# A change to a kernel

A Trainium2 kernel in Tile. Each change is traced through the code before it is run; then its result is given, and at the end why.

## The inputs

From the reference program:

~~~python
kernel_name = 'mk_gnn_ffn_d1_gnn_r8_071fa7'
~~~

The reference program's inputs, by name, type and shape:

~~~text
x: float32 [6250, 256]
src: int32 [100000]
dst: int32 [100000]
edge_attr_96: float32 [100000, 96]
L0_gnn_u: float32 [8, 64]
L0_gnn_W1: float32 [608, 1024]
L0_gnn_b1: float32 [1024]
L0_gnn_W2: float32 [1024, 256]
L0_gnn_b2: float32 [256]
L0_ffn_gate_w: float32 [256, 16]
L0_ffn_gate_b: float32 [16]
L0_ffn_w1: float32 [16, 256, 512]
L0_ffn_b1: float32 [16, 512]
L0_ffn_w2: float32 [16, 512, 256]
L0_ffn_b2: float32 [16, 256]
L0_ffn_gamma: float32 [256]
L0_ffn_beta: float32 [256]
~~~

## The kernel

This version passes the check below. Parts that the changes do not touch are left out, as marked.

~~~python
from contextlib import ExitStack
import concourse.bass as bass
import concourse.tile as tile
from concourse import mybir
from concourse.bass import IndirectOffsetOnAxis, ds
from concourse.masks import make_identity
from concourse._compat import with_exitstack
F32 = mybir.dt.float32
BF16 = mybir.dt.bfloat16
I32 = mybir.dt.int32
U32 = mybir.dt.uint32
AF = mybir.ActivationFunctionType
# ... lines 13 to 16 left out
P = 125
PA = 80
RR = 8
GW = 2
# ... lines 21 to 24 left out
JS = 3
# ... lines 26 to 31 left out
SLOTS = 12
# ... lines 33 to 55 left out
):
    nc = tc.nc
    N, D = x.shape
    E, EF = edge.shape
# ... lines 60 to 64 left out
    EP = P * RR
# ... lines 66 to 81 left out
    assert N == NT * P and E == EJ * P and ER % (E // 100) == 0 and sum(BT) == NT and GW + sum(GR) == NG and sum(IB) == NG
# ... lines 83 to 85 left out
    assert WE % (2 * WB) == 0 and WB * EF <= 512 and N0 == 2 and GW == 2 and WE <= RR * JS and P * GRP[GW - 1][0] <= EP * JR[0] <= ER // 2 and all(i == 1 for i in IB[:GW])
# ... lines 87 to 117 left out
    before = const.tile([128, 128], F32, name="before")
# ... lines 119 to 144 left out
    keep = [di_p.tile([P, RR, j], F32, name="keep%d" % c) for c, j in enumerate(JR)]
    bar = [di_p.tile([P, RR, j], F32, name="bar%d" % c) for c, j in enumerate(JR)]
    kall = di_p.tile([P, len(JR), RR], F32, name="kall")
    rawp = edges.enter_context(tc.tile_pool(name="raw", bufs=2, side="right"))
    chunks = []
    for c, j in enumerate(JR):
        k = -(-j // JS)
        cut = [j * i // k for i in range(k + 1)]
        chunks += [(c, cut[i], cut[i + 1] - cut[i]) for i in reversed(range(k))]
    raws = {}
    def load_edges(i):
        c, s, n = chunks[i]
        e0, J = REG[c]
        raw = rawp.tile([P, RR, JS, EF], F32, name="raw")
        src = edge[e0:e0 + EP * J].rearrange("(p r j) f -> p r j f", p=P, j=J)
        for o, i_ in halves(raw[:, :, :n], src[:, :, s:s + n]):
            nc.sync.dma_start(o.rearrange("p r j f -> p r (j f)"), i_.rearrange("p r j f -> p r (j f)"))
        raws[i] = raw
    rwp = edges.enter_context(tc.tile_pool(name="rw", bufs=2, side="right"))
    ix = edges.enter_context(tc.tile_pool(name="ix", bufs=1, side="right"))
# ... lines 165 to 175 left out
    pTp = banks.enter_context(tc.tile_pool(name="pT", bufs=1, space=PSUM))
# ... lines 177 to 183 left out
    early = rwp.tile([P, RR, JS, 2 * EF], F32, name="rw").rearrange("p r j f -> p (r j f)")
# ... lines 185 to 189 left out
    dis = [ix.tile([P, RR * J + 1], I32, name="di%d" % c) for c, (e0, J) in enumerate(REG)]
# ... lines 191 to 196 left out
    def load_ids(c):
        e0, J = REG[c]
        L, di = RR * J, dis[c]
# ... lines 200 to 204 left out
    def mark_runs(c):
        J = JR[c]
        L, di = RR * J, dis[c]
# ... lines 208 to 212 left out
    def limits():
        nc.vector.tensor_scalar(low, part_i[:100], float(ER // L100), float(P * GRP[GW - 1][0]), op0=OP.is_equal, op1=OP.mult)
        nc.vector.memset(limit, 2.0 * N)
        at_p = ix.tile([100, 1], F32, name="at_p")
        for c in range(len(JR) - 1):
            lo, q = P * GRP[GW + sum(GR[:c + 1]) - 1][0], REG[c][0] // L100 - 1
# ... lines 219 to 221 left out
    def check_order():
        L = L100
        nc.vector.tensor_tensor(viol[:, 0, :], ids100[:, 0:L], ids100[:, 1:L + 1], op=OP.is_gt)
        nc.vector.tensor_tensor(viol[:, 1, :], ids100[:, 0:L], ids100[:, WE:L + WE], op=OP.is_equal)
        nc.vector.scalar_tensor_tensor(viol[:, 1, :], ids100[:, 0:L], float(P * GRP[GW - 1][0]), viol[:, 1, :],
                                       op0=OP.is_ge, op1=OP.mult)
    def check_fit():
        L = L100
        red = ix.tile([100, 3], F32, name="red")
        nc.vector.tensor_reduce(red[:, 0:1], viol.rearrange("p h k -> p (h k)"), AX.X, OP.max)
        nc.vector.tensor_tensor(red[:, 1:2], ids100[:, L - 1:L], limit, op=OP.is_ge)
        nc.vector.tensor_tensor(red[:, 2:3], ids100[:, 0:1], low, op=OP.is_lt)
        ps_v = eps.tile([P, 3], F32, name="ps")
        nc.tensor.matmul(ps_v, ones[:100, :P], red, start=True, stop=True)
        bad = ix.tile([P, 1], F32, name="bad")
        nc.vector.tensor_reduce(bad, ps_v, AX.X, OP.add)
        nc.vector.tensor_scalar(misfit, bad[0:1, :], 1.0, None, op0=OP.min)
        nc.vector.tensor_scalar(shift, bad[0:1, :], 1.0, float(EP * JR[0]), op0=OP.min, op1=OP.mult)
        nc.vector.tensor_scalar(nf, bad, 0.0, None, op0=OP.is_equal)
# ... lines 241 to 250 left out
    def steps():
        for i, (c, s, n) in enumerate(chunks):
# ... lines 253 to 256 left out
            raw, prev = raws.pop(i), prevs.pop(c, None)
            rw = rwp.tile([P, RR, JS, 2 * EF], F32, name="rw")
            bcast = [P, RR, EF]
            for j in reversed(range(n)):
                x_j, su, mx = raw[:, :, j, :], rw[:, :, j, 0:EF], rw[:, :, j, EF:]
# ... lines 262 to 291 left out
        parts, of = [], 0
# ... lines 293 to 298 left out
        for cost, whole, end in steps():
# ... lines 300 to 313 left out
    def chain_runs(c):
        prev = prevs.pop(c)
        ct = chp.tile([P, RR, 2 * EF], F32, name="ct")
        kb, kp, kb2 = (chp.tile([P, RR], F32, name=nm) for nm in ("kbar", "kp", "kbar2"))
        def over_runs():
# ... lines 319 to 323 left out
            run = tuple(a[:, RR - 1, :] for a in prev)
            for h in range(2):
                nc.scalar.copy(ct[:, RR - 1, h * EF:(h + 1) * EF], run[h])
            for r in reversed(range(RR - 1)):
# ... lines 328 to 361 left out
        def to_runs():
            tmp = chp.tile([P, RR, EF], F32, name="tmp")
            for h, k, o0, o1 in ((0, kp, OP.mult, OP.add), (1, kb2, OP.min, OP.max)):
                cs = ct[:, :, h * EF:(h + 1) * EF]
                nc.vector.tensor_tensor(tmp, over_runs.pc[:, None, h * EF:(h + 1) * EF].to_broadcast([P, RR, EF]),
                                        k[:, :, None].to_broadcast([P, RR, EF]), op=o0)
# ... lines 368 to 397 left out
        nc.vector.tensor_scalar(before, row_i, part_i, None, op0=OP.is_gt)
# ... lines 399 to 401 left out
    def node_cols(b):
        g0 = sum(IB[:b])
        return GRP[g0 + IB[b] - 1][0], GRP[g0][1]
    def find_block(t):
        junk = ix.tile([P, NBK], BF16, name="junk")
        nc.scalar.activation(junk, b1r, AF.Sign, scale=-1.0, bias=nhalf[:, t:t + 1], accum_out=acc1[:, t:t + 1])
    def take_blocks(a, z):
# ... lines 409 to 412 left out
        for t in reversed(range(a, z)):
# ... lines 414 to 417 left out
    def find_edge(t):
        junk = ix.tile([P, NBK], BF16, name="junk")
        nc.scalar.activation(junk[:, :KB], gbs_.pop(t), AF.Sign, scale=-1.0, bias=nhalf[:, t:t + 1],
                             accum_out=acc2[:, t:t + 1])
    ends = {}
    def bounds(b):
        a, z = node_cols(b)
        n = z - a
        cols = slice(a, z)
        nc.vector.tensor_scalar(rp[:, cols], acc2[:, cols], float(KB), 0.5, op0=OP.add, op1=OP.mult)
        nc.vector.scalar_tensor_tensor(rp[:, cols], blk_f[:, cols], float(KB), rp[:, cols], op0=OP.mult, op1=OP.add)
        ends[b] = ps_e = pGp.tile([P, GS * NE], F32, name="pg")
        nc.tensor.matmul(ps_e[:, :n], sh, rp[:, cols], start=True, stop=False)
        nc.tensor.matmul(ps_e[:, :n], wrap, rp[:, a + 1:z + 1], start=False, stop=True)
    def counts(b):
        a, z = node_cols(b)
        cols = slice(a, z)
        cnt = ix.tile([P, GS * max(IB)], F32, name="cnt")[:, 0:z - a]
        nc.vector.tensor_sub(cnt, ends[b], rp[:, cols])
        nc.vector.scalar_tensor_tensor(cnt, cnt, nf, cnt_f[:, cols], op0=OP.mult, op1=OP.add)
        nc.vector.tensor_scalar(ne_n[:, cols], cnt, 1.0, None, op0=OP.min)
        nc.vector.tensor_scalar(rc_n[:, cols], cnt, 1.0, None, op0=OP.max)
        nc.vector.reciprocal(rc_n[:, cols], rc_n[:, cols])
        if b < GW:
            nc.vector.tensor_scalar(nw[:, a - W0:z - W0], ne_n[:, cols], nf, None, op0=OP.mult)
    W0 = GRP[GW - 1][0]
# ... lines 444 to 447 left out
    def index_windows(g):
        a, z = GRP[g]
        n = z - a
        def tmp(name):
            return ix.tile([P, GS * max(IB)], F32, name=name)[:, 0:n]
        end, at_f, thr = tmp("end"), tmp("f"), tmp("m")
        nc.vector.tensor_copy(end, ends[g][:, :n])
        ends[g] = end
        nc.vector.tensor_scalar(at_f, end, float(-WE), 0.0, op0=OP.add, op1=OP.max)
        nc.vector.tensor_scalar(win_i[:, a - W0:z - W0], at_f, float(EF), None, op0=OP.mult)
        nc.vector.tensor_sub(thr, rp[:, a:z], at_f)
        G[g]["mk"] = mk = ix.tile([P, GS, 2, WE], F32, name="mk", bufs=2)
        nc.vector.tensor_tensor(mk[:, :n, 0], row_i[:P, None, 0:WE].to_broadcast([P, n, WE]),
                                thr[:, :, None].to_broadcast([P, n, WE]), op=OP.is_ge)
        nc.vector.tensor_scalar(mk[:, :n, 1], mk[:, :n, 0], 2.0, -1.0, op0=OP.mult, op1=OP.add)
        nc.vector.tensor_scalar(mk[:, :n, 1], mk[:, :n, 1], BIG, None, op0=OP.mult)
        G[g]["at"] = ld.tile([P, GS, 128 * (KC - DC + 1)], F32, name="at")
    def take_window(g, i, w):
        j = GRP[g][0] - W0 + i
        nc.gpsimd.indirect_dma_start(out=w.rearrange("p k f -> p (k f)"), out_offset=None, in_=flat,
                                     in_offset=IndirectOffsetOnAxis(ap=win_i[:, j:j + 1], axis=0))
        G[g].setdefault("win", []).append(w)
# ... lines 470 to 495 left out
        nc.vector.tensor_reduce(G[g]["at"][:, i, 0:EF], G[g]["pw"][i].rearrange("p (k f) -> p f k", f=EF), AX.X, OP.add)
# ... lines 497 to 509 left out
    def mean_window(g, i):
        t = GRP[g][0] + i
        mean(G[g]["at"][:, i, :], rc_n[:, t:t + 1])
    def index_nodes(b):
        a, z = node_cols(b)
# ... lines 515 to 519 left out
        end = tmp("end")
# ... lines 521 to 559 left out
    def stats_x(g, half):
        a, z = GRP[g]
        n, xt = z - a, G[g]["xt"]
        if half == 0:
            G[g]["mv"] = sm.tile([P, GS, 2], F32, name="mva")
        for i in range(n)[half * 2:half * 2 + 2]:
            bs = sm.tile([P, 6], F32, name="bsa")
            nc.vector.bn_stats(bs, xt[:, i, :])
            nc.vector.bn_aggr(G[g]["mv"][:, i, :], bs)
    def root_x(g):
        n = GRP[g][1] - GRP[g][0]
        G[g]["rs"] = rs = sm.tile([P, GS], F32, name="rsa")
        nc.scalar.activation(rs[:, :n], G[g]["mv"][:, :n, 1], AF.Sqrt, bias=eps_t)
    def scale_x(g):
        n = GRP[g][1] - GRP[g][0]
        rs, mv = G[g]["rs"], G[g]["mv"]
        G[g]["nb"], G[g]["rs1"] = nb, rs1 = sm.tile([P, GS], F32, name="nba"), sm.tile([P, GS], F32, name="rs1")
        nc.vector.reciprocal(rs[:, :n], rs[:, :n])
        nc.vector.scalar_tensor_tensor(nb[:, :n], mv[:, :n, 0], -1.0, rs[:, :n], op0=OP.mult, op1=OP.mult)
        nc.vector.tensor_scalar(rs1[:, :n], rs[:, :n], 1.0, None, op0=OP.add)
    def norm_x(g):
        n = GRP[g][1] - GRP[g][0]
        G[g]["xn"] = xn = wk.tile([P, GS, D], F32, name="xn", bufs=1)
        for i in range(n):
            nc.scalar.activation(xn[:, i, :], G[g]["xt"][:, i, :], AF.Identity, scale=G[g]["rs"][:, i:i + 1],
                                 bias=G[g]["nb"][:, i:i + 1])
# ... lines 586 to 595 left out
            G[g]["at"] = ld.tile([P, GS, 128 * (KC - DC + 1)], F32, name="at")
# ... lines 597 to 619 left out
        pT = pTp.tile([128, GS * P], F32, name="pT")
# ... lines 621 to 676 left out
        pT = pTp.tile([128, GS * P], F32, name="pT")
# ... lines 678 to 750 left out
        for nm, bufs in (("tb", 1), ("wp", 3), ("xg", 4), ("bk", 3)):
# ... lines 752 to 862 left out
        pX = pTp.tile([128, DC, 2, 128], F32, name="pT")
# ... lines 864 to 871 left out
            nc.vector.tensor_copy(to_i, xb[:, :, D + 1])
        else:
            far = MB["xg"].tile([128, 2], F32, name="far")
            nc.vector.tensor_scalar(far, MB["half"], MB["seen"][:, b - NA:b - NA + 1], float(2 * N), op0=OP.is_lt, op1=OP.mult)
            nc.vector.tensor_tensor(to_i, xb[:, :, D + 1], far, op=OP.add)
    def run_block(b, end):
        xT, wt, xb = (BL[b][nm] for nm in ("xT", "wt", "xb"))
        hb = MB["bk"].tile([128, FC, SB], F32, name="hb")
        pB = [acc().rearrange("p (h r) -> p h r", h=2) for _ in range(FC // 2)]
        for half in range(2):
            for i in range(FC // 2):
                m = 2 * i + half
                for k in range(DC):
                    nc.tensor.matmul(pB[i][:, half, :], wt[:, k * FF + m * 128:k * FF + (m + 1) * 128], xT[:, k, :],
                                     start=(k == 0), stop=(k == DC - 1))
                bias = wt[:, B1O + m:B1O + m + 1]
                if half:
                    nc.vector.tensor_scalar(hb[:, m, :], pB[i][:, 1, :], bias, 0.0, op0=OP.add, op1=OP.max)
                else:
                    nc.scalar.activation(hb[:, m, :], pB[i][:, 0, :], AF.Relu, bias=bias)
            if half == 0 and b + 1 < end:
                turn_block(b + 1)
        pY = acc().rearrange("p (h d) -> p h d", h=2)
        order = [2 * i + half for half in range(2) for i in range(FC // 2)]
        for h in range(2):
            for m in order:
                nc.tensor.matmul(pY[:, h, :], hb[:, m, h * 128:(h + 1) * 128], wt[:, W2O + m * D:W2O + (m + 1) * D],
                                 start=(m == order[0]), stop=(m == order[-1]))
        yb = MB["bk"].tile([128, 2, D], F32, name="yb")
        nc.vector.tensor_tensor(yb, pY, xb[:, :, 0:D], op=OP.add)
        for h in range(2):
            nc.scalar.activation(yb[:, h, :], yb[:, h, :], AF.Copy, scale=xb[:, h, D:D + 1])
            d = nc.gpsimd.indirect_dma_start(out=y_d[:, :],
                                             out_offset=IndirectOffsetOnAxis(ap=BL[b]["to"][:, h:h + 1], axis=0),
                                             in_=yb[:, h, :], in_offset=None, bounds_check=2 * N - 1, oob_is_err=False)
            tc.declare_no_dep(d.ins, group="back", reason="each row has a place of its own")
            tc.add_to_no_dep_group("back", d.ins)
            nc.gpsimd.memset(gap, 0.0)
        if b + 3 < end:
            load_block(b + 3)
    tasks = []
    def at_slot(T, fn, *a, cost=0.0):
        tasks.append((T, len(tasks), fn, a, cost))
    stream = edge_stream()
    cuts = []
    def edges_until(c):
        while not stored[c]:
            tell_pe(True)
            next(stream, None)
    def run_edges(us):
        while us > 0:
            tell_pe(True)
            us -= next(stream) or 0.0
    region = [None] * GW + [c for c, k in enumerate(GR) for _ in range(k)]
    for g, (a, z) in enumerate(GRP):
        B, n = SLOTS * g, z - a
        for m in range(HC):
            at_slot(B + m, hidden, g, m)
        for i in range(n):
            at_slot(B + HC + i, output, g, i)
    for g, (a, z) in enumerate(GRP):
        B, n = SLOTS * g, z - a
        if g:
            if g > 1:
                at_slot(max(0, B - 20), take_x, g)
                at_slot(B - 14, stats_x, g, 0, cost=1.2)
                at_slot(B - 13, stats_x, g, 1, cost=1.2)
            if g > 1:
                at_slot(B - 11, root_x, g)
                at_slot(B - 10, scale_x, g, cost=0.5)
            at_slot(B - 9, norm_x, g)
            for i in range(n):
                if g >= GW:
                    late = 3 if g == GW else 0
                    at_slot(B - 10 + late + i // 2, take_edges, region[g], g, i)
                    at_slot(B - 9 + late + i // 2, take_carry, region[g], g, i)
                else:
                    for h in range(2):
                        at_slot(2 * i + h, cut_window, g, i, h * WE // 2, (h + 1) * WE // 2, None)
                        at_slot(2 * i + 1 + h, sum_half, g, i, h)
# ... lines 952 to 958 stand in the diff
            for i in range(n if g >= GW else 0):
                at_slot(B - (4 if g == GW else 6) + i // 2, join_edges, g, i, cost=0.6)
                at_slot(B - (4 if g == GW else 5) + i // 2, mask_edges, g, i)
            for k in range(DC, KC + 1):
                at_slot(B - 3 + k - DC + (1 if g == GW and k < DC + 2 else 0), turn, g, k)
        for i in range(n):
            at_slot(B + HC + 1 + i, residual, g, i, cost=1.1)
        early = GS - n
        at_slot(B + SLOTS + 1 - early, root_b, g)
        at_slot(B + SLOTS + 2 - early, scale_b, g, cost=0.3)
        at_slot(B + SLOTS + 3, norm_b, g)
        for k in range(DC):
            at_slot(B + SLOTS + 4 + k, turn_b, g, k)
        at_slot(B + SLOTS + 6, logits, g)
        at_slot(B + SLOTS + 7, choose, g, cost=2.2)
        at_slot(B + SLOTS + 8, rank, g, cost=1.3)
        at_slot(B + SLOTS + 9, rank_2, g)
        at_slot(B + SLOTS + 10, place, g, cost=1.5)
        for i in range(n):
            at_slot(B + SLOTS + 11 + i // 2, send, g, i)
    T = SLOTS * (NG - 3) + 21
    at_slot(T, open_experts)
    at_slot(T, count_full)
    at_slot(T + 1, table_full)
    at_slot(T + 3, table_full_2)
    for b in range(3):
        at_slot(T + 4 + b, load_block, b)
    T = SLOTS * (NG - 1) + HC + GRP[-1][1] - GRP[-1][0]
    at_slot(T, turn_block, 0)
    for b in range(NA):
        at_slot(T + 1.6 * b, run_block, b, NB)
    at_slot(T + 13, count_all)
    at_slot(T + 14, table_rest)
    at_slot(T + 15, table_rest_2)
    at_slot(T + 16, open_x1)
    assert 1.6 * (NA - 3) > 16
    for b in range(GW, len(IB)):
        a, z = node_cols(b)
        U = max(0, SLOTS * (sum(IB[:b]) - 1) - 10 - (z - a))
        for i, t in enumerate(reversed(range(a, z))):
            if b > GW:
                at_slot(U + i, find_block, t)
            at_slot(U + i + GS + 3, find_edge, t)
        for t0 in range(z - GS, a - GS, -GS):
            t1 = t0 + GS
            at_slot(U + z - t1 + GS, take_blocks, max(t0, a), t1, cost=0.5)
        T = max(0, SLOTS * sum(IB[:b]) - (13 if b == GW else 12))
        at_slot(T, bounds, b, cost=0.4)
        at_slot(T + 1, index_nodes, b, cost=4.0)
        at_slot(T + 1, counts, b, cost=1.0)
    def fill_rows():
        nc.vector.memset(fill[:, D + 1:], float(2 * N))
        for h in range(SB // 128):
            nc.gpsimd.dma_start(xg_d.rearrange("(e n) d -> n e d", n=N)[h * 128:(h + 1) * 128],
                                fill[:, None, :].to_broadcast([128, NE, DR]))
    at_slot(4, fill_rows)
    def loads_1():
        take_x(0)
        nc.sync.dma_start(w1x, w1[0:KC * 128].rearrange("(k p) h -> p k h", p=128))
        for q in range(4):
            nc.sync.dma_start(w1r[q * KR:(q + 1) * KR],
                              w1[KC * 128:KC * 128 + KR].rearrange("k (j m n) -> k m j n", m=4, n=128)[:, q])
        take_x(1)
        load_ids(0)
    def loads_2():
        nc.gpsimd.dma_start(w1u, w1[D + 3 * EF:D + 3 * EF + GF])
        nc.gpsimd.dma_start(u0, u[0:1].rearrange("a g -> g a"))
        nc.gpsimd.dma_start(b1c, b1.rearrange("(k p) -> p k", p=128))
    def loads_3():
        nc.sync.dma_start(b2b, bass.AP(tensor=b2.tensor, offset=b2.offset, ap=[[0, P], [1, D]]))
        nc.sync.dma_start(gws, gate_w.rearrange("(k p) e -> p k e", p=128))
        nc.sync.dma_start(gbs, bass.AP(tensor=gate_b.tensor, offset=gate_b.offset, ap=[[0, P], [1, NE]]))
    def global_part():
        ps_u = eps.tile([128, HC], F32, name="ps")
        for m in range(HC):
            nc.tensor.matmul(ps_u[:, m:m + 1], w1u[:, m * 128:(m + 1) * 128], u0, start=True, stop=True)
        nc.vector.tensor_add(c1, ps_u, b1c)
    def windows_of(t, n):
        t = t.rearrange("p r j f -> p (r j f)")
        return [t[:, h * WE * EF:(h + 1) * WE * EF].rearrange("p (k f) -> p k f", f=EF) for h in range(n)]
    a, z = GRP[0]
    a1, z1 = GRP[1]
    base.append(chp.tile([P, RR, 2 * EF], F32, name="ct").rearrange("p r f -> p (r f)")[:, 0:(NT - W0) * 2 * EF]
                .rearrange("p (t f) -> p t f", f=2 * EF))
    w1u = wk.tile([P, GS, D], F32, name="xn", bufs=1).rearrange("p i d -> p (i d)")[:GF, 0:HID]
    cut_x = windows_of(xrp.tile([P, GS, 2, DR], F32, name="xr"), 1)[0]
    cut_w = w2s[:P].rearrange("p k d -> p (k d)")[:, 0:WE * EF].rearrange("p (k f) -> p k f", f=EF)
    with tc.manual_schedule():
        load_all_ids()
        loads_1()
        nc.gpsimd.memset(base[0], 0.0)
        loads_2()
        more_constants()
        limits()
# ... lines 1053 to 1084 stand in the diff
        space = chp.tile([P, RR, EF], F32, name="tmp").rearrange("p r f -> p (r f)")
        et, ob = space[:, 0:EF + 1], space[:, P:P + 2 * (EF + 1)].rearrange("p (h f) -> p h f", h=2)
        far, df = space[0:1, P:2 * P], space[0:1, 3 * P:4 * P]
        dt_ = space[0:1, 4 * P:5 * P].bitcast(I32)
        dst_v = dst.rearrange("(a b) -> a b", b=P)
        for lo in range(0, N, NC):
            sums = [wk.tile([128, KC + 1, GS * P], F32, name="inT").rearrange("p k n -> p (k n)")[:EF + 1] for _ in range(2)]
            nc.vector.memset(sums[0], 0.0)
            nc.vector.memset(sums[1], -BIG)
            with tc.For_i(0, EJ, 1) as i:
                nc.vector.memset(et[:, EF:], 1.0)
                nc.sync.dma_start(et[:, 0:EF], edge[ds(i * P, P), :])
                nc.sync.dma_start(dt_, dst_v[ds(i, 1), :])
                pt = pTp.tile([128, GS * P], F32, name="pT")[:EF + 1, :P]
                nc.tensor.transpose(pt, et, ident[:P, :P])
                nc.vector.tensor_scalar(df, dt_, float(-lo), None, op0=OP.add)
                nc.vector.tensor_scalar(far, df, 0.0, float(2 * N), op0=OP.is_lt, op1=OP.mult)
                nc.vector.tensor_add(df, df, far)
                nc.vector.tensor_scalar(dt_, df, float(NC), None, op0=OP.min)
                with tc.For_i(0, P, 5) as j0:
                    for j in range(5):
                        v = nc.vector.value_load(dt_[0:1, ds(j0 + j, 1)], min_val=0, max_val=NC)
                        for h, op in ((0, OP.add), (1, OP.max)):
                            nc.vector.tensor_tensor(sums[h][:, ds(v, 1)], sums[h][:, ds(v, 1)], pt[:, ds(j0 + j, 1)], op=op)
            for n0 in range(0, min(NC, N - lo), P):
                n = min(P, NC - n0, N - lo - n0)
                po = acc(P)[:, 0:D]
                for h in range(2):
                    nc.tensor.transpose(po[:n, h * (EF + 1):(h + 1) * (EF + 1)], sums[h][:, n0:n0 + n],
                                        ident[:EF + 1, :EF + 1])
                nc.scalar.copy(ob[:n].rearrange("p h f -> p (h f)"), po[:n, 0:2 * (EF + 1)])
                nc.sync.dma_start(rows_d[lo + n0:lo + n0 + n, :].rearrange("p (h f) -> p h f", h=2), ob[:n, :, 0:EF])
                for t in range((lo + n0) // P, (lo + n0 + n - 1) // P + 1):
                    q0, q1 = max(lo + n0, t * P), min(lo + n0 + n, (t + 1) * P)
                    nc.sync.dma_start(cnt_f[q0 - t * P:q1 - t * P, t:t + 1], ob[q0 - lo - n0:q1 - lo - n0, 0, EF:])
        nc.sync.dma_start(base[0], rows_d[W0 * P:NT * P].rearrange("(i p) f -> p i f", p=P))
        nc.vector.tensor_scalar(nw, cnt_f[:, W0:], 1.0, None, op0=OP.min)
# ... lines 1122 to 1135 stand in the diff
            cut = (cut_w, cut_x)[i]
            cut_window_2(0, i, WE // 2, WE, cut)
            cut_window(0, i, 0, WE // 2, cut)
            for half in range(2):
                sum_window(0, i, cut, half)
        for i in range(z - a):
            max_window(0, i)
            add_window(0, i)
            mask_window(0, i)
            mean_window(0, i)
        counts(1)
        nc.sync.dma_start(w2s, w2.rearrange("(k p) d -> p k d", p=128))
        for k in range(DC, KC + 1):
            turn(0, k)
        cuts += [cut_x]
        for i in range(2):
            load_edges(i)
        for c in range(1, len(JR)):
            load_ids(c)
        keep_x(0)
        tasks.sort(key=lambda t: t[:2])
        T, credit = 0, SLOT
        clock[0] = 0
        for slot, _, fn, args, cost in tasks:
            while slot > T:
                tell_pe()
                while credit > 0 and T >= SLOTS * (GW - 1) - 3:
                    cost_e = next(stream, None)
                    if cost_e is None:
                        break
                    credit -= cost_e
                g = min(T // SLOTS, NG - 1)
                T, credit = T + 1, min(credit, 0.0) + SLOT * (GRP[g][1] - GRP[g][0]) / GS
                clock[0] = T
            if fn is take_edges:
                edges_until(args[0])
            fn(*args)
            credit -= cost
        for b in range(NA, NS):
            run_block(b, NS)
            if b % 4 == 0 and b // 4 - NA // 4 - 1 <= len(BATCH) // 2:
                load_x1()
    with tc.If(nc.values_load(MB["more"][0:1, 0:1]) != 0):
        with tc.manual_schedule():
            for b in range(NS, min(NB, NS + 3)):
                load_block(b)
            turn_block(NS)
            for b in range(NS, NB):
                run_block(b, NB)
    MB["pools"].close()
    banks.close()
    X1, gmb, btb = MB["X1"], MB["gmb"], MB["btb"]
    with tc.tile_pool(name="yl", bufs=5) as yl, tc.tile_pool(name="ft", bufs=3) as ft, \
            tc.tile_pool(name="py", bufs=8, space=PSUM) as py, \
            tc.tile_pool(name="fm", bufs=max(BT) + 2) as fm, tc.manual_schedule():
        ys, outs, sums = {}, {}, {}
        def load_y(k):
            n = BT[k]
            ys[k] = [yl.tile([P, max(BT), D], F32, name="yk%d" % c)[:, 0:n] for c in range(2)]
            for c in range(2):
                for o, i in halves(ys[k][c], of_batch(y_d[c * N:(c + 1) * N, :], k)):
                    nc.sync.dma_start(o, i)
        def add_y(k):
            ps = []
            for i in range(BT[k]):
                if i % 2 == 0:
                    bank = py.tile([P, 2, D], F32, name="py")
                ps.append(bank[:, i % 2, :])
                for c in range(2):
                    nc.tensor.matmul(ps[i], ident[:P, :P], ys[k][c][:, i, :], start=(c == 0), stop=(c == 1))
            ys.pop(k)
            sums[k] = ps
        def stats_y(k):
            n, ps = BT[k], sums[k]
            mv = fm.tile([P, max(BT), 2], F32, name="mvc")[:, 0:n]
            rs, nb = (fm.tile([P, max(BT)], F32, name=nm)[:, 0:n] for nm in ("rsc", "nbc"))
            for i in range(n):
                bs = fm.tile([P, 6], F32, name="bsc")
                nc.vector.bn_stats(bs, ps[i])
                nc.vector.bn_aggr(mv[:, i, :], bs)
# ... lines 1216 to 1274 left out
~~~

## The check

Each version is built for the chip and then run in the instruction-level simulator with its race detector on. The run must end, and the outputs must be finite and agree with the reference within bounds. A version can fail by a data race, a semaphore race, a deadlock, NaN or inf, wrong values, a read of memory that it has not written, or a refusal by the build. The simulator fills memory that was never written with NaN and refuses most reads of bytes that still belong to an earlier tile. Tile gives a tile its slot at its first write; tiles of one tag take their slots in the order in which the code first writes them, while other ready work may be reordered; a deadlock over slots is found when the kernel is built.

## Change 1, to the kernel above

~~~diff
--- before.py
+++ after.py
@@ -952,7 +952,7 @@
                     at_slot(2 * i + 1, max_window, g, i, cost=4.7)
                     at_slot(2 * i + 2, add_window, g, i, cost=0.9)
                     at_slot(2 * i + 2, mask_window, g, i, cost=0.4)
-                    at_slot(2 * i + 3, mean_window, g, i)
+                    at_slot(min(2 * i + 5, SLOTS - 2), mean_window, g, i)
             at_slot(B - 7, keep_x, g)
             for k in range(DC):
                 at_slot(B - 6 + k, turn, g, k)
@@ -1053,32 +1053,14 @@
         nc.scalar.copy(gap, eps_t[0:1])
         nc.vector.memset(fill, 0.0)
         block_starts()
+        check_order()
         for t in reversed(range(a, z)):
             find_block(t)
         take_blocks(a, z)
         for t in reversed(range(a1, z1)):
             find_block(t)
+        check_fit()
         take_blocks(a1, z1)
-        check_order()
-        check_fit()
-        global_part()
-        stats_x(0, 0)
-        for t in reversed(range(*node_cols(GW))):
-            find_block(t)
-        for t in reversed(range(a, z)):
-            find_edge(t)
-        bounds(0)
-        index_windows(0)
-        for i in range(z - a):
-            take_window(0, i, windows_of(rawp.tile([P, RR, JS, EF], F32, name="raw"), 1)[0])
-        root_x(0)
-        scale_x(0)
-        norm_x(0)
-        stats_x(1, 0)
-        stats_x(1, 1)
-        root_x(1)
-        scale_x(1)
-        loads_3()
         bad_v = nc.values_load(misfit[0:1, 0:1])
     with tc.If(bad_v != 0):
         NC = (KC + 1) * GS * P - 1
@@ -1122,14 +1104,32 @@
         for t in range(NT - W0):
             nc.vector.tensor_scalar(base[0][:, t, :], base[0][:, t, :], nw[:, t:t + 1], None, op0=OP.mult)
     with tc.manual_schedule():
+        global_part()
+        stats_x(0, 0)
+        for t in reversed(range(a, z)):
+            find_edge(t)
+        bounds(0)
+        index_windows(0)
+        for i in range(z - a):
+            take_window(0, i, windows_of(rawp.tile([P, RR, JS, EF], F32, name="raw"), 1)[0])
+        root_x(0)
         counts(0)
         for t in reversed(range(a1, z1)):
             find_edge(t)
+        scale_x(0)
+        norm_x(0)
         bounds(1)
         index_windows(1)
         for h in range(2):
             for w in windows_of(rwp.tile([P, RR, JS, 2 * EF], F32, name="rw"), 2):
                 take_window(1, len(G[1].get("win", [])), w)
+        stats_x(1, 0)
+        stats_x(1, 1)
+        root_x(1)
+        scale_x(1)
+        loads_3()
+        for t in reversed(range(*node_cols(GW))):
+            find_block(t)
         for k in range(DC):
             turn(0, k)
         for i in range(z - a):
~~~

### Trace

1. Hunk by hunk.
 - Hunk 1: the slot of `mean_window` for window group 1 goes from `2 * i + 3` to `min(2 * i + 5, SLOTS - 2)`. It touches `G[1]["at"]`, `rc_n` and the task order.
 - Hunk 2: `check_order` and `check_fit` move up among the block searches (`viol`, `red`, PSUM tag `ps`). The work of groups 0 and 1 leaves the first block.
 - Hunk 3: that work reappears after the `If`, interleaved with `counts(0)` and the searches of group 1 (tags `junk`, `end`, `xn`, `raw`, `rw`, `pg`, `ps`, and the `sm` statistics).

2. Is anything read by the moved checks written later than before? `check_order` reads `ids100`, which `load_all_ids()` fills by its name. `check_fit` reads `viol`, `limit` and `low`; `limits()` writes the last two. `check_order` still precedes `check_fit`, and `misfit` is written there before `values_load`. The definitions of `ids100` and `viol` are left out. In the printed lines the searches write only `junk`, `acc1` and the block gathers.

3. Does `find_edge` lose its gathers? `take_blocks(a, z)` and `take_blocks(a1, z1)` both still run before any `find_edge`, so `gbs_.pop(t)` finds its key. As before, both gathers are outstanding together. `find_block` of `node_cols(GW)` now runs last. Its `acc1` columns are used by the scheduled `take_blocks`, and the task loop starts after this code. The line `if b > GW` shows that this one call is still needed, and it is present.

4. `ends` and `rp`: `bounds(0)` writes PSUM `ends[0]`, `index_windows(0)` copies it to the `end` tile, and `counts(0)` reads it. Only then does `index_windows(1)` take `end` again. `bounds(1)` reads `rp[:, a + 1:z + 1]`, whose last column belongs to group 0, because `node_cols` descends; `bounds(0)` precedes it.

5. The `xn` slot has one buffer and first holds `w1u`. `global_part` reads `w1u` through the matmuls into `ps_u`; `norm_x(0)` comes later and claims the slot. `turn(0, k)` follows `norm_x(0)`. The order for group 0 is `stats_x`, `root_x`, `scale_x`, `norm_x`, and group 1's statistics come after it, as before. `loads_3` still precedes the task loop.

6. Can the fallback branch damage a moved operand? It writes `base[0]`, `rows_d`, `cnt_f`, `nw`, and tiles of tags `tmp`, `inT`, `pT`, plus whatever `acc(P)` yields. `x` tiles, `b1c`, `u0`, `w1u` and `acc1` are not among them. Both `counts` calls already stood after the branch. The two `raw` tiles are now first written after the `If`; no `raw` tile appears in the printed code before it. The second `rw` tile can wait for `early`, whose printed uses precede it.

7. Hunk 1 by hand, `SLOTS` = 12, group 1, B = 12. Two `rw` tiles give two windows each, so n = 4.
 - `mean_window`: i = 0 at 5 (was 3), i = 1 at 7, i = 2 at 9, i = 3 at min(11, 10) = 10 (was 9).
 - `mask_window` for i = 3 stays at 8, so the mean still follows sum and mask.
 - `turn(1, DC)` is at 9, `turn(1, DC + 1)` at 10, and a third chunk at 11.

 Sorting uses `t[:2]`; at equal slots insertion order decides, and the mean was inserted before the turns. So the mean of tile 3 comes before chunk DC+1 but after chunk DC.

8. Does chunk DC contain mean columns? The sum is at `0:EF`. The scratch tile needs 8·EF ≥ 5·125, so EF ≥ 79; `et` ends before P, so EF ≤ 124. Each chunk is 128 columns. A mean at `EF:2*EF` would reach into chunk DC, and `turn(1, DC)` would read unwritten bytes for tile 3. A mean at `2*EF:3*EF` starts at 158 or later, outside chunk DC, and chunk DC+1 at slot 10 is early enough. The body of `mean` is left out. The carried rows are a sum and a max side by side over `2 * EF`, which fits a row of sum, max, mean, though it does not prove it.

9. Weighing: the moved blocks keep each producer before its consumer, and no printed line shows a cycle of slots. The riskiest access is `turn(1, DC)` at slot 9, ahead of `mean_window(1, 3)` at 10. The cap `SLOTS - 2` coincides with chunk DC+1's turn, and the insertion order closes that case if the mean is the last third of the row. A pass is the likelier forecast.

Verdict before the run: it passes the check (chance of passing: 66 in 100).

### Result

The version passed the check. It also gave the right result on a Trainium2 chip.

## Why change 1 passed

A near version deadlocked:

~~~text
DeadlockException: Deadlock detected!
Tile end_999 (needed by I-1002, InstTensorCopy from kernel.py::454) is waiting for a slot of tag 'end' (without tag= or offset=, a tile's tag is its name) of pool 'ix' (bufs=1); all of that tag's slots are held by end_956.
Tile pT_1078 (needed by I-1079, InstMatmult from kernel.py::626) is waiting for a slot of tag 'pT' (without tag= or offset=, a tile's tag is its name) of pool 'pT' (bufs=1); all of that tag's slots are held by pT_1074.
If the tiles on a line above must be live at the same time, raise bufs= for their tag or give some of them another tag.
  line 1271, in kernel: with _tile.TileContext(nc) as tc:
~~~

From that version to this one:

~~~diff
--- before.py
+++ after.py
@@ -1105,4 +1105,5 @@
             nc.vector.tensor_scalar(base[0][:, t, :], base[0][:, t, :], nw[:, t:t + 1], None, op0=OP.mult)
     with tc.manual_schedule():
+        global_part()
         stats_x(0, 0)
         for t in reversed(range(a, z)):
@@ -1113,4 +1114,5 @@
             take_window(0, i, windows_of(rawp.tile([P, RR, JS, EF], F32, name="raw"), 1)[0])
         root_x(0)
+        counts(0)
         for t in reversed(range(a1, z1)):
             find_edge(t)
@@ -1122,10 +1124,8 @@
             for w in windows_of(rwp.tile([P, RR, JS, 2 * EF], F32, name="rw"), 2):
                 take_window(1, len(G[1].get("win", [])), w)
-        counts(0)
         stats_x(1, 0)
         stats_x(1, 1)
         root_x(1)
         scale_x(1)
-        global_part()
         loads_3()
         for t in reversed(range(*node_cols(GW))):
~~~

The place that could most easily have broken is the `end` tag. `index_windows` copies the bounds with `nc.vector.tensor_copy(end, ends[g][:, :n])` and then sets `ends[g] = end`. `counts(0)` reads that tile through `nc.vector.tensor_sub(cnt, ends[b], rp[:, cols])`. The pool `ix` has `bufs=1`, so group 1's `end` gets the slot only after the last reader of group 0's tile. In this version `counts(0)` stands between `root_x(0)` and the `find_edge` loop of `a1, z1`, ahead of `index_windows(1)`, so the slot is free in time.

The near version put `counts(0)` after `index_windows(1)` and the window loads. There `end_999`, needed by I-1002, an InstTensorCopy, waits for the slot held by `end_956`, whose last reader stands behind that copy on the vector engine: a cycle. The rule of one slot per tag is in the code and the message. The `pT_1078` line is likely the same stall passed on, since `turn` is left out.

Moving `global_part()` is not shown to matter: the message names neither `xn` nor `ps`. No run of that move without the move of `counts(0)` is shown.

The later mean also holds: `mean_window` of tile 3 is at slot 10, inserted before the turn at 10, and the pass shows that the turn at 9 does not need it.

The trace in hindsight. The forecast was right. Step 4 decided it: it set the `end` copy, the read in `counts(0)` and the later `index_windows(1)` in order, which is the order the near version broke, though it did not spell out the deadlock. Recounted: means at 5, 7, 9, 10; mask at 8; EF between 79 and 124; 2 * EF at least 158.

Step 8 rested on the left-out body of `mean`, step 7's third chunk on a left-out KC and DC, and step 6 on left-out uses of `early`. The result settles that chunk DC reads no unwritten mean and that `early` blocks nothing; it does not show the column of the mean.

To carry over. When straight-line work under a manual schedule is re-interleaved, check for each tag with `bufs=1` that the last reader of the old tile, also one reached through a dictionary such as `ends`, comes before the first write of the next tile on that engine.
